# Shifted-window attention block followed by a top-two expert mixture

A Trainium2 kernel in raw Bass, and a series of changes to it. Each change is traced through the code, then its result is given.

The kernel runs 16 units through two normalizations, window attention with a residual, and a router that mixes the two best experts per token. One generator, `program`, gives every engine queue the same list of steps: a prologue, macro steps that each hold several units at different stages, a loop of two macro steps per trip, and a tail. Sync issues most of the copies, GpSimd centres and scales the norms and finishes the expert weights, Scalar does squares, exponentials and PSUM drains, Vector does reductions and elementwise steps, and Tensor does the products and transposes. Semaphores alone order the engines: the last instruction of a step usually raises one, and `upto` turns a unit and an index into the count to wait for. Most buffers exist once or twice, so a writer also waits for the last reader of the unit or step before.

## The inputs

The reference program's inputs, by name, type and shape:

~~~text
x: float32 [16, 56, 56, 32]
L0_conv_w_qkv: float32 [32, 96]
L0_conv_b_qkv: float32 [96]
L0_conv_w_proj: float32 [32, 32]
L0_conv_b_proj: float32 [32]
L0_conv_rel_table: float32 [169, 4]
L0_ffn_router_w: float32 [32, 8]
L0_ffn_router_b: float32 [8]
L0_ffn_expert_w: float32 [8, 32, 32]
L0_ffn_expert_b: float32 [8, 32]
~~~

## The kernel

This version passes the check below. Parts that the changes do not touch are left out, as marked.

~~~python
from contextlib import ExitStack
import numpy as np
import concourse.bass as bass
from concourse import mybir
F32 = mybir.dt.float32
F32R = mybir.dt.float32r
BF16 = mybir.dt.bfloat16
ALU = mybir.AluOpType
ACT = mybir.ActivationFunctionType
AX = mybir.AxisListType.X
IMAGES, SIDE, C = 16, 56, 32
WS, SHIFT, HEADS = 7, 3, 4
D = C // HEADS
SCALE = float(D) ** -0.5
N = WS * WS
E = 8
UNITS = 16
ROWS = 2 * SIDE
A = 4
Q = 16
TOK = A * WS
COLS = Q * N
HALF = COLS // 2
EVEN = N + 1
PAD = 64
SLOT = 32
HN = HEADS * N
GROUPS = 4
LN1_EPS, LN2_EPS = 1e-6, 1e-5
BELOW_ALL = -3.0e38
ROW_CUTS = ((0, 48), (48, 53), (53, 56))
COL_CUTS = ((0, 25), (25, 28))
TRANSFERS = 2 * len(ROW_CUTS) * len(COL_CUTS)
PRE_FILLS = 12
TOKEN_FILLS = 5
WEIGHT_FILLS = 19
AHEAD = 6
MIX_PRODUCTS = (5, 9, 13, 16)
SHIFT_STEP = 2
TOP2_STEPS = 22
PROBS_STEP = 15
GAP_STEP = 9
NORM1 = ("load", "norm1_center", "norm1_square", "norm1_scale")
PRE_ORDER = ("keep", "xt", "xt", "prepare", "qk", "qk", "qk", "qk", "place", "v", "v", "ob", "ob", "obt", "obt")
LATE = ("replicate", "wt", "mix", "mix_drain", "final", "store")
SIDE_TASKS = {
# ... lines 47 to 60 left out
PROLOGUE = tuple((0, name) for name in NORM1 + ("keep",)) + ((1, "load"),) + tuple(
# ... lines 62 to 64 left out
TAIL = ((0, 6), (1, 2), (0, 2), (1, 2), (0, 3), (1, 1), (0, 3), (1, 1), (0, 3), (1, 1), (0, 7), (1, 12), (2, 24))
class Unit:
    def __init__(self, n, slab, par, number=None):
        self.n, self.slab, self.par = n, slab, par
        self.number = number
    def has_before(self, back):
        return self.number is None or self.number >= back
    def has_after(self):
        return self.number is None or self.number < UNITS - 1
    def after(self):
        return Unit(self.n + 1, None, None)
    def before(self, back):
        return Unit(self.n - back, None, None)
def fixed(n):
    return Unit(n, n // 2, n % 2, n)
def in_loop(it, offset):
    return Unit(it * 2 + offset, it + offset // 2, offset % 2)
def macro_step(older, post, att, ahead, next_unit):
    def side(place):
        for name, i in SIDE_TASKS.get(place, ()):
            unit = (next_unit if name in NORM1 else ahead if name in PRE_ORDER else
                    older if name in LATE else post)
            if unit is not None:
                yield name, unit, i
# ... lines 89 to 114 left out
def program(eng):
    unit = [fixed(n) for n in range(UNITS)] + [None, None]
    seen = []
    for n, name in PROLOGUE:
        k = seen.count((n, name))
        seen.append((n, name))
        yield name, unit[n], k
        if name == "maximum" and k == 3:
            yield "split", unit[0], 0
    yield "shift", unit[0], 0
    yield from macro_step(None, None, *unit[0:3])
    yield from macro_step(None, *unit[0:4])
    yield from macro_step(*unit[0:5])
    yield from macro_step(*unit[1:6])
    with eng.Fori(0, (UNITS - 6) // 2) as it:
        near = [in_loop(it, 2 + k) for k in range(6)]
        yield from macro_step(*near[0:5])
        yield from macro_step(*near[1:6])
    yield from macro_step(*unit[UNITS - 4:UNITS + 1])
    yield from macro_step(*unit[UNITS - 3:UNITS + 2])
    tasks = [task for place in sorted(SIDE_TASKS) for task in SIDE_TASKS[place]]
    yield "spread_sums", unit[UNITS - 1], GROUPS - 1
    yield "invert", unit[UNITS - 1], 2 * GROUPS - 2
    yield "invert", unit[UNITS - 1], 2 * GROUPS - 1
    late = [task for task in tasks if task[0] in LATE]
    rest = [task for task in tasks if task[0] not in NORM1 + PRE_ORDER + LATE]
    chains = [[(name, unit[UNITS - 2], i) for name, i in late], [(name, unit[UNITS - 1], i) for name, i in rest],
              [(name, unit[UNITS - 1], i) for name, i in late]]
    for chain, count in TAIL:
        for _ in range(count):
            yield chains[chain].pop(0)
    assert not any(chains)
def shape_constants():
# ... lines 148 to 166 left out
    rank = np.tile(np.arange(E, 0, -1, dtype=np.float32), (128, 1))
# ... lines 168 to 172 left out
CONST_COLS = {"ident": 128, "mask": 4 * PAD, "rank": E}
CONST_BF16_COLS = {"identb": 128, "first3": 128, "shift_sel": 4 * 2 * 128, "weight_sel": E * 128}
WEIGHT_COLS = {"wq": 128, "wk": 128, "biases": 4, "wv": 4 * C, "w_proj_o": 2 * C, "w_proj_b": 4 * 128,
               "wr": A * E, "rb": E, "bv_raw": C, "eb_raw": 128, "we": 2 * C}
def side_by_side(parts, cols):
    whole = np.zeros((128, sum(cols.values())), np.float32)
    c0 = 0
    for name, n in cols.items():
        flat = parts[name].reshape(parts[name].shape[0], n)
        whole[:flat.shape[0], c0:c0 + n] = flat
        c0 += n
    return whole
# ... lines 185 to 214 left out
def metaformer_block(nc, x, weights, rel_table, consts, consts_bf16, out):
    with ExitStack() as ctx:
        def sb(name, shape, dt=F32):
            return ctx.enter_context(nc.sbuf_tensor(name, shape, dt))
        def bank(name):
            return ctx.enter_context(nc.psum_tensor(name, [128, 512], F32))
# ... lines 221 to 245 left out
        eb_rest = sb("eb_rest", [96, 128])
        eb = sb("eb", [96, 3, 128], BF16)
        bv_rest = sb("bv_rest", [3, C])
        bv_parts = sb("bv_parts", [3, 3, C], BF16)
        bv_rows = sb("bv_rows", [3, 2, C])
        bv = sb("bv", [128, Q, C], BF16)
        minus_half = sb("minus_half", [ROWS, TOK])
        xin = sb("xin", [ROWS, A, WS, C])
        x_kept = [sb(f"x_kept{i}", [ROWS, A, WS, C]) for i in range(2)]
        xc1 = sb("xc1", [ROWS, WS, A, C])
        sq = sb("sq", [ROWS, WS, A, C])
        st1 = sb("st1", [ROWS, 5, TOK])
        xt = sb("xt", [128, Q, WS, WS])
# ... lines 259 to 283 left out
        zt = sb("zt", [128, A, HALF])
        ps_max, ps_scores, ps_pv = bank("ps_max"), bank("ps_scores"), bank("ps_pv")
        ps_pre, ps_acc = bank("ps_pre"), bank("ps_acc")
        ps_token, ps_weight = bank("ps_token"), [bank(f"ps_weight{i}") for i in range(2)]
        per_unit = {
            "x_loaded": 16 * TRANSFERS, "x_kept_ready": 16, "out_stored": 16 * TRANSFERS,
            "sum1": 1, "mean1": 1, "centered1": 1, "squared1": 1, "sqsum1": 1, "var1": 1,
            "rstd1": 1, "normed1": 1,
            "sum2": 1, "mean2": 1, "centered2": 1, "squared2": 1, "sqsum2": 1, "var2": 1,
            "rstd2": 1, "normed2": 1,
            "pre_filled": PRE_FILLS, "pre_drained": PRE_FILLS,
            "q_placed": 16 * A * HEADS, "k_placed": 16 * A,
            "max_filled": Q, "max_taken": Q, "shift_rounded": GROUPS, "shift_split": GROUPS,
            "shift_turned": GROUPS, "shift_rows_ready": GROUPS,
            "scores_filled": Q, "probs_ready": Q, "pv_done": Q, "pv_drained": GROUPS,
            "sums_spread": GROUPS, "sums_inverted": 2 * GROUPS, "o_normed": 2 * GROUPS,
            "projected": 2, "y_drained": 2, "sum_drained": 2,
            "token_filled": TOKEN_FILLS, "token_drained": TOKEN_FILLS,
            "weight_filled": WEIGHT_FILLS, "weight_drained": WEIGHT_FILLS,
            "top2_step": TOP2_STEPS, "gap_exp": 1, "x4_first": 16 * A, "x4_ready": 16 * 3, "mixed": 4,
        }
        def sem(name):
            return ctx.enter_context(nc.semaphore(name))
        x_loaded = sem("x_loaded")
        x_kept_ready = sem("x_kept_ready")
        out_stored = sem("out_stored")
        sum1 = sem("sum1")
        mean1 = sem("mean1")
        centered1 = sem("centered1")
        squared1 = sem("squared1")
        sqsum1 = sem("sqsum1")
        var1 = sem("var1")
        rstd1 = sem("rstd1")
        normed1 = sem("normed1")
        sum2 = sem("sum2")
        mean2 = sem("mean2")
        centered2 = sem("centered2")
        squared2 = sem("squared2")
        sqsum2 = sem("sqsum2")
        var2 = sem("var2")
        rstd2 = sem("rstd2")
        normed2 = sem("normed2")
        pre_filled = sem("pre_filled")
        pre_drained = sem("pre_drained")
        q_placed = sem("q_placed")
        k_placed = sem("k_placed")
# ... lines 330 to 345 left out
        token_filled = sem("token_filled")
        token_drained = sem("token_drained")
        weight_filled = sem("weight_filled")
        weight_drained = sem("weight_drained")
        top2_step = sem("top2_step")
        gap_exp = sem("gap_exp")
        x4_first = sem("x4_first")
        x4_ready = sem("x4_ready")
        mixed = sem("mixed")
        zeroed = sem("zeroed")
        zeroed_even = sem("zeroed_even")
        zeroed_odd = sem("zeroed_odd")
        odd_v_zeroed = sem("odd_v_zeroed")
# ... lines 359 to 363 left out
        weights_ready = sem("weights_ready")
        def upto(name, unit, i=None):
            k = per_unit[name]
            return unit.n * k + (k if i is None else i + 1)
        def over(s, n):
            return s.unsqueeze(2).to_broadcast([s.shape[0], s.shape[1], n])
        def pieces(dram, tile, unit):
            view = tile.rearrange("p j k c -> p (j k) c")
            for b in range(2):
                for r0, r1 in ROW_CUTS:
                    for c0, c1 in COL_CUTS:
                        h = (r0 + SHIFT) % SIDE
                        w = (TOK * unit.par + c0 + SHIFT) % SIDE
                        yield (view[SIDE * b + r0:SIDE * b + r1, c0:c1, :],
                               dram[unit.slab * 2 + b, h:h + r1 - r0, w:w + c1 - c0, :])
        def rel_loads():
            line = (2 * WS - 1) * HEADS
            for g in range(2):
                for mj in range(WS):
                    row = PAD * g + mj * WS
                    yield (rel_raw[row:row + WS, :, :, :].rearrange("p i j h -> p i (j h)"),
                           bass.AP(rel_table.tensor, rel_table.offset + mj * HEADS, [[line, WS], [line, WS], [1, WS * HEADS]]))
        rel_list = list(rel_loads())
        def pre_bank(v, fill):
            return ps_token if v.number == 0 and fill % 2 else ps_pre
        def pre_free(v, fill):
            operands = (-1, -1, 1, 1, 1, 1, 1, 1, 7, 7, 9, 9)[fill]
            return max(operands, fill - 2) if v.number == 0 else fill - 1
        def max_bank(u, q):
            return ps_token if u.number == 0 and q < AHEAD and q % 2 else ps_max
        block = ctx.enter_context(nc.Block())
        @block.sync
        def _(sp):
            def load(v, _):
                if v.has_before(1):
                    sp.wait_ge(centered1, upto("centered1", v.before(1)))
                    sp.wait_ge(x_kept_ready, upto("x_kept_ready", v.before(1)))
                for tile, dram in pieces(x, xin, v):
                    sp.dma_start(tile, dram).then_inc(x_loaded, 16)
            def keep(v, _):
                sp.wait_ge(x_loaded, upto("x_loaded", v))
                if v.has_before(2):
                    sp.wait_ge(token_drained, upto("token_drained", v.before(2), 1))
                sp.dma_start(x_kept[v.par].rearrange("p j k c -> p (j k c)"),
                             xin.rearrange("p j k c -> p (j k c)")).then_inc(x_kept_ready, 16)
            def place(v, _):
                sp.wait_ge(pre_drained, upto("pre_drained", v, 5))
                if v.has_before(2):
                    sp.wait_ge(scores_filled, upto("scores_filled", v.before(2)))
                if v.number == 0:
                    sp.wait_ge(zeroed, 1)
                    sp.wait_ge(zeroed_even, 1)
                if v.number == 1:
                    sp.wait_ge(zeroed_odd, 1)
                for h in range(HEADS):
                    for a in range(A):
                        r = slice(C * a + D * h, C * a + D * h + D)
                        sp.dma_start(qbd[v.par][r, :, h, :], qp[r, :, :]).then_inc(q_placed, 16)
                for a in range(A):
                    r = slice(C * a, C * a + C)
                    sp.dma_start(kz[v.par][r, :, a, :], kp[r, :, :]).then_inc(k_placed, 16)
            def replicate(w, _):
                sp.wait_ge(token_drained, upto("token_drained", w, 3))
                if w.has_before(1):
                    sp.wait_ge(mixed, upto("mixed", w.before(1)))
                for a in range(A):
                    sp.dma_start(x4[0:C, a, :], x2t[C * a:C * a + C, :]).then_inc(x4_first, 16)
                sp.wait_ge(x4_first, upto("x4_first", w))
                for e in range(1, 4):
                    sp.dma_start(x4[C * e:C * e + C, :, :].rearrange("p a t -> p (a t)"),
                                 x4[0:C, :, :].rearrange("p a t -> p (a t)")).then_inc(x4_ready, 16)
            def store(w, _):
                sp.wait_ge(weight_drained, upto("weight_drained", w))
                for tile, dram in pieces(out, x2[w.par], w):
                    sp.dma_start(dram, tile).then_inc(out_stored, 16)
            for step, unit, i in program(sp):
                if step == "load":
                    load(unit, i)
                    if unit.number == 0:
                        sp.wait_ge(rel_zeroed, 1)
                        for dst, src in rel_list:
                            sp.dma_start(dst, src).then_inc(rel_loaded, 16)
                elif step == "keep":
                    keep(unit, i)
                elif step == "place":
                    place(unit, i)
                elif step == "replicate":
                    replicate(unit, i)
                elif step == "store":
                    store(unit, i)
            sp.wait_ge(out_stored, UNITS * per_unit["out_stored"])
        @block.gpsimd
        def _(pool):
            def norm1_center(v, _):
                pool.wait_ge(mean1, upto("mean1", v))
                if v.has_before(1):
                    pool.wait_ge(pre_filled, upto("pre_filled", v.before(1), 1))
                nc.gpsimd.tensor_tensor(
                    xc1[:, :, :, :], xin.rearrange("p j k c -> p k j c"),
                    st1[:, 1, :].rearrange("p (j k) -> p k j", j=A).unsqueeze(3).to_broadcast([ROWS, WS, A, C]),
                    ALU.add).then_inc(centered1, 1)
            def norm1_scale(v, _):
                pool.wait_ge(var1, upto("var1", v))
                nc.gpsimd.tensor_tensor(st1[:, 4, :], st1[:, 3, :], minus_half[:, :], ALU.pow).then_inc(rstd1, 1)
                pool.wait_ge(rstd1, upto("rstd1", v))
                pool.wait_ge(squared1, upto("squared1", v))
                xc = xc1[:, :, :, :].rearrange("p k j c -> p (k j) c")
                nc.gpsimd.tensor_tensor(xc, xc, over(st1[:, 4, :], C), ALU.mult).then_inc(normed1, 1)
            def norm2_center(w, _):
                pool.wait_ge(mean2, upto("mean2", w))
                if w.has_before(1):
                    pool.wait_ge(token_filled, upto("token_filled", w.before(1), 3))
                nc.gpsimd.tensor_tensor(
                    xc2[:, :, :, :], x2[w.par].rearrange("p j k c -> p k j c"),
                    st2[:, 1, :].rearrange("p (j k) -> p k j", j=A).unsqueeze(3).to_broadcast([ROWS, WS, A, C]),
                    ALU.add).then_inc(centered2, 1)
            def norm2_scale(w, _):
                pool.wait_ge(var2, upto("var2", w))
                nc.gpsimd.tensor_tensor(st2[:, 4, :], st2[:, 3, :], minus_half[:, :], ALU.pow).then_inc(rstd2, 1)
                pool.wait_ge(rstd2, upto("rstd2", w))
                pool.wait_ge(squared2, upto("squared2", w))
                xc = xc2[:, :, :, :].rearrange("p k j c -> p (k j) c")
                nc.gpsimd.tensor_tensor(xc, xc, over(st2[:, 4, :], C), ALU.mult).then_inc(normed2, 1)
            def invert(u, i):
                g, half = divmod(i, 2)
                quads = slice(2 * half, 2 * half + 2)
                pool.wait_ge(sums_inverted, upto("sums_inverted", u, i))
                if i == 0:
                    if u.has_before(1):
                        pool.wait_ge(projected, upto("projected", u.before(1), 1))
                nc.gpsimd.tensor_tensor(
                    on[:, :, 4 * g + 2 * half:4 * g + 2 * half + 2, :], oe[g % 2][:, quads, :, :].rearrange("p q s n -> p s q n"),
                    rz[g % 2][:, quads, :, :].rearrange("p q s n -> p s q n"), ALU.mult).then_inc(o_normed, 1)
            at = [0]
            def link(ins, w):
                ins.then_inc(top2_step, 1)
                pool.wait_ge(top2_step, upto("top2_step", w, at[0]))
                at[0] += 1
            def top2(w, i):
                tt = nc.gpsimd.tensor_tensor
                if i == 5:
                    at[0] = PROBS_STEP
                    pool.wait_ge(top2_step, upto("top2_step", w, PROBS_STEP - 1))
                    link(tt(pick1[:, :, :], pick1[:, :, :], over(top[:, 5, :], E), ALU.mult), w)
                    link(tt(pick2[:, :, :], pick2[:, :, :], over(top[:, 4, :], E), ALU.mult), w)
# ... lines 509 to 513 left out
                if i == 6:
                    if w.has_before(1):
                        pool.wait_ge(weight_filled, upto("weight_filled", w.before(1), 0))
                    link(tt(parts[0], view(pick1), view(pick2), ALU.add), w)
                    link(tt(rest, whole, parts[0], ALU.subtract), w)
                else:
                    link(tt(parts[1], whole, parts[0], ALU.subtract), w)
                    link(tt(parts[2], rest, parts[1], ALU.subtract), w)
                    assert at[0] == TOP2_STEPS, at[0]
            nc.gpsimd.memset(minus_half[:, :], -0.5)
            nc.gpsimd.memset(qbd[0][:, :, :, :], 0.0)
            nc.gpsimd.memset(kz[0][:, :, :, :], 0.0).then_inc(zeroed_even, 1)
            for step, unit, i in program(pool):
                if step == "norm1_center":
                    norm1_center(unit, i)
                elif step == "norm1_scale":
                    norm1_scale(unit, i)
                elif step == "norm2_center":
                    norm2_center(unit, i)
# ... lines 533 to 538 left out
                elif step == "place" and unit.number == 0:
                    nc.gpsimd.memset(qbd[1][:, :, :, :], 0.0)
                    nc.gpsimd.memset(kz[1][:, :, :, :], 0.0)
                    nc.gpsimd.memset(mr[1][:, :], 0.0).then_inc(zeroed_odd, 1)
        @block.scalar
        def _(act):
            def norm1_square(v, _):
                if v.has_before(3):
                    act.wait_ge(sqsum2, upto("sqsum2", v.before(3)))
                else:
                    if v.has_before(1):
                        act.wait_ge(sqsum1, upto("sqsum1", v.before(1)))
                act.wait_ge(centered1, upto("centered1", v))
                nc.scalar.activation(sq[:, :, :, :], xc1[:, :, :, :], ACT.Square).then_inc(squared1, 1)
            def norm2_square(w, _):
                if w.number is None or w.number + 2 < UNITS:
                    act.wait_ge(sqsum1, upto("sqsum1", Unit(w.n + 2, None, None)))
                else:
                    act.wait_ge(sqsum2, upto("sqsum2", w.before(1)))
                act.wait_ge(centered2, upto("centered2", w))
                nc.scalar.activation(sq[:, :, :, :], xc2[:, :, :, :], ACT.Square).then_inc(squared2, 1)
# ... lines 560 to 616 left out
                        act.wait_ge(scores_filled, upto("scores_filled", u.before(1), 4 * (g + 2) + 3))
                if u.number == 0 and g == 1:
                    act.wait_ge(zeroed_odd, 1)
                nc.scalar.copy(mr[g % 2][0:32, :], ps_scores[0:32, 0:HN // 2].bitcast(BF16)).then_inc(shift_rows_ready, 1)
            def exponentials(u, q):
                act.wait_ge(scores_filled, upto("scores_filled", u, q))
                nc.scalar.activation(pt[q % 2][:, :, :, :].rearrange("p s h n -> p (s h n)"),
                                          ps_scores[:, 0:2 * HN], ACT.Exp).then_inc(probs_ready, 1)
            def pv_drain(u, g):
                act.wait_ge(pv_done, upto("pv_done", u, 4 * g + 3))
                if g >= 2:
                    act.wait_ge(o_normed, upto("o_normed", u, 2 * (g - 2) + 1))
                else:
                    if u.has_before(1):
                        act.wait_ge(o_normed, upto("o_normed", u.before(1), 2 * (g + 2) + 1))
                nc.scalar.copy(oe[g % 2][:, :, :, :].rearrange("p q s n -> p (q s n)"), ps_pv[:, 0:HALF]).then_inc(pv_drained, 1)
            def y_drain(w, b):
                act.wait_ge(projected, upto("projected", w, b))
# ... lines 635 to 643 left out
            def x2t_drain(w, i):
                act.wait_ge(token_filled, upto("token_filled", w, 2 + i))
                if i == 0:
                    if w.has_before(1):
                        act.wait_ge(x4_ready, upto("x4_ready", w.before(1)))
                c0, c1 = (0, 4 * ROWS) if i == 0 else (4 * ROWS, COLS)
                nc.scalar.copy(x2t[:, c0:c1], ps_token[:, 0:c1 - c0]).then_inc(token_drained, 1)
            def top2_exp(w, _):
                act.wait_ge(top2_step, upto("top2_step", w, GAP_STEP))
                nc.scalar.activation(top[:, 3, :], top[:, 2, :], ACT.Exp).then_inc(gap_exp, 1)
            def wt_drain(w, _):
                act.wait_ge(weight_filled, upto("weight_filled", w, 0))
                nc.scalar.copy(wt[:, :], ps_weight[0][0:96, 0:COLS // 2].bitcast(BF16)).then_inc(weight_drained, 1)
            def mix_drain(w, half):
                act.wait_ge(mixed, upto("mixed", w, 2 * half + 1))
                if half == 0:
                    if w.has_after():
                        act.wait_ge(token_filled, upto("token_filled", w.after(), 1))
                    else:
                        act.wait_ge(weight_filled, upto("weight_filled", w.before(1)))
                nc.scalar.copy(ym[:, :, :].rearrange("p k r -> p (k r)")[:, HALF * half:HALF * half + HALF],
                                    ps_acc[:, 0:HALF]).then_inc(sum_drained, 1)
            act.dma_start(const_tile[:, :], consts).then_inc(consts_loaded, 16)
            act.dma_start(weight_tile[:, :], weights).then_inc(weights_loaded, 16)
            act.dma_start(const_bf16_tile[:, :], consts_bf16).then_inc(weights_loaded, 16)
            for step, unit, i in program(act):
                if step == "norm1_square":
                    norm1_square(unit, i)
                elif step == "norm2_square":
                    norm2_square(unit, i)
                elif step == "prepare" and unit.number == 0:
                    act.wait_ge(weights_ready, 1)
# ... lines 676 to 702 left out
        def _(dve):
            def norm1_center(v, _):
                dve.wait_ge(x_loaded, upto("x_loaded", v))
                if v.has_before(1):
                    dve.wait_ge(centered1, upto("centered1", v.before(1)))
                nc.vector.tensor_reduce(st1[:, 0, :], xin.rearrange("p j k c -> p (j k) c"), AX, ALU.add).then_inc(sum1, 1)
                dve.wait_ge(sum1, upto("sum1", v))
                nc.vector.tensor_scalar(st1[:, 1, :], st1[:, 0, :], -1.0 / C, None, ALU.mult).then_inc(mean1, 1)
            def norm1_scale(v, _):
                dve.wait_ge(squared1, upto("squared1", v))
                if v.has_before(1):
                    dve.wait_ge(normed1, upto("normed1", v.before(1)))
                nc.vector.tensor_reduce(st1[:, 2, :], sq[:, :, :, :].rearrange("p k j c -> p (k j) c"), AX, ALU.add).then_inc(sqsum1, 1)
                dve.wait_ge(sqsum1, upto("sqsum1", v))
                nc.vector.tensor_scalar(st1[:, 3, :], st1[:, 2, :], 1.0 / C, LN1_EPS, ALU.mult, ALU.add).then_inc(var1, 1)
            def norm2_center(w, _):
                dve.wait_ge(token_drained, upto("token_drained", w, 1))
                if w.has_before(1):
                    dve.wait_ge(centered2, upto("centered2", w.before(1)))
                nc.vector.tensor_reduce(st2[:, 0, :], x2[w.par].rearrange("p j k c -> p (j k) c"), AX, ALU.add).then_inc(sum2, 1)
                dve.wait_ge(sum2, upto("sum2", w))
                nc.vector.tensor_scalar(st2[:, 1, :], st2[:, 0, :], -1.0 / C, None, ALU.mult).then_inc(mean2, 1)
            def norm2_scale(w, _):
                dve.wait_ge(squared2, upto("squared2", w))
                if w.has_before(1):
                    dve.wait_ge(normed2, upto("normed2", w.before(1)))
                nc.vector.tensor_reduce(st2[:, 2, :], sq[:, :, :, :].rearrange("p k j c -> p (k j) c"), AX, ALU.add).then_inc(sqsum2, 1)
                dve.wait_ge(sqsum2, upto("sqsum2", w))
                nc.vector.tensor_scalar(st2[:, 3, :], st2[:, 2, :], 1.0 / C, LN2_EPS, ALU.mult, ALU.add).then_inc(var2, 1)
            def maximum(u, q):
                dve.wait_ge(max_filled, upto("max_filled", u, q))
                nc.vector.tensor_reduce(
                    mx[(q // 4) % 2][:, :, q % 4, :],
                    max_bank(u, q)[0:2 * N, 0:2 * A * EVEN].rearrange("p (s a m) -> p s a m", s=2, a=A)[:, :, :, 0:N], AX, ALU.max).then_inc(max_taken, 1)
            def split(u, g):
                m = mx[g % 2].rearrange("p s q a -> p s (q a)")
                hi, lo = ms[g % 2][:, :, 0, :], ms[g % 2][:, :, 1, :]
                dve.wait_ge(max_taken, upto("max_taken", u, 4 * g + 3))
                if g >= 2:
                    dve.wait_ge(shift_turned, upto("shift_turned", u, g - 2))
                else:
                    if u.has_before(1):
                        dve.wait_ge(shift_turned, upto("shift_turned", u.before(1), g + 2))
                nc.vector.tensor_scalar(hi, m, -1.0, None, ALU.mult).then_inc(shift_rounded, 1)
                dve.wait_ge(shift_rounded, upto("shift_rounded", u, g))
                nc.vector.scalar_tensor_tensor(out=lo, in0=m, scalar=-1.0, in1=hi, op0=ALU.mult,
                                                    op1=ALU.subtract).then_inc(shift_split, 1)
            def spread_sums(u, g):
                dve.wait_ge(pv_drained, upto("pv_drained", u, g))
                if g >= 2:
                    dve.wait_ge(o_normed, upto("o_normed", u, 2 * (g - 2) + 1))
                else:
                    if u.has_before(1):
                        dve.wait_ge(o_normed, upto("o_normed", u.before(1), 2 * (g + 2) + 1))
                nc.vector.memset(waited[:, :], 0.0)
                nc.vector.stream_shuffle(rz[g % 2][:, :, :, :].rearrange("p q s n -> p (q s n)"),
                                         oe[g % 2][:, :, :, :].rearrange("p q s n -> p (q s n)"),
                                         [16 + k % 16 for k in range(SLOT)]).then_inc(sums_spread, 1)
            def invert(u, i):
                g, half = divmod(i, 2)
                if half == 0:
                    dve.wait_ge(sums_spread, upto("sums_spread", u, g))
                sums = rz[g % 2][:, 2 * half:2 * half + 2, :, :].rearrange("p q s n -> p (q s n)")
                nc.vector.reciprocal(sums, sums).then_inc(sums_inverted, 1)
            def residual(w, i):
                dve.wait_ge(token_filled, upto("token_filled", w, i))
                if i == 0:
                    dve.wait_ge(x_kept_ready, upto("x_kept_ready", w))
                k0, k1 = (0, 4) if i == 0 else (4, 7)
                if i == 0:
                    if w.has_before(2):
                        dve.wait_ge(out_stored, upto("out_stored", w.before(2)))
                nc.vector.tensor_tensor(
                    x2[w.par][:, :, k0:k1, :].rearrange("p j k c -> p k j c"),
                    ps_token[0:ROWS, 0:(k1 - k0) * 128].rearrange("p (k j c) -> p k j c", j=A, c=C),
                    x_kept[w.par][:, :, k0:k1, :].rearrange("p j k c -> p k j c"), ALU.add).then_inc(token_drained, 1)
            def router(w, _):
                dve.wait_ge(token_filled, upto("token_filled", w, 4))
                nc.vector.tensor_tensor(
                    logits[:, :, :], ps_token[0:ROWS, 0:TOK * E].rearrange("p (t e) -> p t e", e=E),
                    rb[:, :].unsqueeze(1).to_broadcast([ROWS, TOK, E]), ALU.add).then_inc(token_drained, 1)
            at = [0]
            def link(ins, w):
                ins.then_inc(top2_step, 1)
                dve.wait_ge(top2_step, upto("top2_step", w, at[0]))
                at[0] += 1
            def at_largest(w, vals, m):
                link(nc.vector.tensor_reduce(top[:, m, :], vals, AX, ALU.max), w)
                link(nc.vector.tensor_tensor(tmp[:, :, :], vals, over(top[:, m, :], E), ALU.is_equal), w)
                link(nc.vector.tensor_tensor(tmp[:, :, :], tmp[:, :, :],
                                             rank[:, :].unsqueeze(1).to_broadcast([ROWS, TOK, E]), ALU.mult), w)
            def first_of_them(w, r, pick):
                link(nc.vector.tensor_reduce(top[:, r, :], tmp[:, :, :], AX, ALU.max), w)
                link(nc.vector.tensor_tensor(pick, tmp[:, :, :], over(top[:, r, :], E), ALU.is_equal), w)
            def top2(w, i):
                tt, V = nc.vector.tensor_tensor, nc.vector
                if i == 0:
                    at[0] = 0
                    dve.wait_ge(token_drained, upto("token_drained", w, 4))
                    if w.has_before(1):
                        dve.wait_ge(top2_step, upto("top2_step", w.before(1)))
                    at_largest(w, logits[:, :, :], 0)
                elif i == 1:
                    first_of_them(w, 7, pick1[:, :, :])
                    link(V.scalar_tensor_tensor(out=logits[:, :, :], in0=pick1[:, :, :], scalar=BELOW_ALL,
                                                in1=logits[:, :, :], op0=ALU.mult, op1=ALU.add), w)
                elif i == 2:
                    at_largest(w, logits[:, :, :], 1)
                    if w.has_before(1):
                        dve.wait_ge(gap_exp, upto("gap_exp", w.before(1)))
                    assert at[0] == GAP_STEP
                    link(tt(top[:, 2, :], top[:, 1, :], top[:, 0, :], ALU.subtract), w)
                elif i == 3:
                    first_of_them(w, 6, pick2[:, :, :])
                else:
                    dve.wait_ge(gap_exp, upto("gap_exp", w))
                    link(V.tensor_scalar(top[:, 4, :], top[:, 3, :], 1.0, None, ALU.add), w)
                    link(V.reciprocal(top[:, 5, :], top[:, 4, :]), w)
                    link(tt(top[:, 4, :], top[:, 3, :], top[:, 5, :], ALU.mult), w)
                    assert at[0] == PROBS_STEP
            def mix(w, i):
# ... lines 824 to 827 left out
                if i == 0:
                    dve.wait_ge(x4_ready, upto("x4_ready", w))
                if eh == 0 and half:
                    dve.wait_ge(mixed, upto("mixed", w, 0))
                elif eh == 0:
                    if w.has_before(1):
                        dve.wait_ge(mixed, upto("mixed", w.before(1), 2))
                tokens = x4[:, a, HALF * half:HALF * half + HALF]
                nc.vector.tensor_tensor(tokens if eh else zt[:, a, :], ps_weight[(1 + i) % 2][:, 0:HALF], tokens,
                                        ALU.mult).then_inc(weight_drained, 1)
            def final(w, i):
                dve.wait_ge(weight_filled, upto("weight_filled", w, 17 + i))
                k0, k1 = (0, 4) if i == 0 else (4, 7)
                tokens = x2[w.par][:, :, k0:k1, :].rearrange("p j k c -> p k j c")
                nc.vector.tensor_tensor(
                    tokens, ps_weight[(17 + i) % 2][0:ROWS, 0:(k1 - k0) * 128].rearrange("p (k j c) -> p k j c", j=A, c=C),
                    tokens, ALU.add).then_inc(weight_drained, 1)
            V = nc.vector
            def ones(buf):
                for g in range(2):
                    ins = V.memset(buf[PAD * g:PAD * g + N, :, :, :, 16 + D * g:16 + D * g + D].rearrange(
                        "p q s h t -> p (q s h) t"), 1.0)
                return ins
            count = [0]
            def chain(ins):
                ins.then_inc(weight_step, 1)
                count[0] += 1
                dve.wait_ge(weight_step, count[0])
# ... lines 856 to 923 left out
        def _(pe):
# ... lines 925 to 933 left out
            def qk(v, i):
                pe.wait_ge(pre_drained, upto("pre_drained", v, pre_free(v, 2 + i)))
                b = i % 2
                mm(pre_bank(v, 2 + i)[:, 0:HALF], (wq if i < 2 else wk)[:, :],
                        xt[:, 8 * b:8 * b + 8, :, :].rearrange("p q k i -> p (q k i)"), start=True, stop=True).then_inc(pre_filled, 1)
# ... lines 939 to 963 left out
            def ob_turn(v, i):
                pe.wait_ge(pre_drained, upto("pre_drained", v, pre_free(v, 10 + i)))
                for k in range(4):
                    ins = nc.tensor.transpose(pre_bank(v, 10 + i)[:, 128 * k:128 * k + 128],
                                              obs[:, 4 * i + k, :, :, :, :].rearrange("p b h s t -> p (b h s t)"),
                                              ident[:, :])
                ins.then_inc(pre_filled, 1)
            def max_scores(u, q):
                if u.number == 0 and q < AHEAD:
                    if q >= 2:
                        pe.wait_ge(max_taken, upto("max_taken", u, q - 2))
                    elif q == 1:
                        pe.wait_ge(pre_drained, upto("pre_drained", u))
                else:
                    pe.wait_ge(max_taken, upto("max_taken", u, q - 1))
                if q == 0:
                    pe.wait_ge(q_placed, upto("q_placed", u))
# ... lines 981 to 986 left out
            def shift_turn(u, g):
                pe.wait_ge(shift_split, upto("shift_split", u, g))
                for s in range(2):
                    ins = nc.tensor.transpose(
                        ps_scores[0:32, :].bitcast(BF16)[:, 2 * N * s:2 * N * s + 2 * N],
                        ms[g % 2][:, s, :, :].rearrange("p k r -> p (k r)"), identb[0:2 * N, 0:2 * N])
                ins.then_inc(shift_turned, 1)
            def scores(u, q):
                if q % 4 == SHIFT_STEP + 1:
                    if q + 1 < Q:
                        pe.wait_ge(shift_rows_ready, upto("shift_rows_ready", u, q // 4 + 1))
                    elif u.has_after():
                        pe.wait_ge(shift_rows_ready, upto("shift_rows_ready", u.after(), 0))
                elif q == 0:
                    pe.wait_ge(shift_rows_ready, upto("shift_rows_ready", u, 0))
                for p in range(2):
                    dst = ps_scores[:, HN * p:HN * p + HN]
                    mm(dst, shift_sel[:, q % 4, p, :], mr[(q // 4) % 2][:, :], start=True, stop=False)
                    ins = mm(dst, kz[u.par][:, q, 2 * p:2 * p + 2, :].rearrange("p a m -> p (a m)"),
                             qbd[u.par][:, q, :, :].rearrange("p h n -> p (h n)"), start=False, stop=True)
                ins.then_inc(scores_filled, 1)
            def pv(u, q):
                pe.wait_ge(probs_ready, upto("probs_ready", u, q))
                if q % 4 == 0:
                    if q // 4 or u.has_before(1):
                        pe.wait_ge(pv_drained, upto("pv_drained", u, q // 4 - 1))
                for p in range(2):
                    c0 = (2 * (q % 4) + p) * N
                    for h in range(HEADS):
                        ins = mm(ps_pv[SLOT * h:SLOT * h + SLOT, c0:c0 + N], vb[u.par][:, q, p, h, :],
                                 pt[q % 2][:, p, h, :], start=True, stop=True)
                ins.then_inc(pv_done, 1)
            def y(w, b):
                if b:
# ... lines 1021 to 1036 left out
            def turn_back(bank, i):
                for k in range(*((0, 4) if i == 0 else (4, 7))):
                    ins = nc.tensor.transpose(bank[0:ROWS, (k % 4) * 128:(k % 4) * 128 + 128], ym[:, k, :],
                                              ident[:, :])
                return ins
            def back(w, i):
                pe.wait_ge(y_drained, upto("y_drained", w))
                if i or w.has_before(1):
                    pe.wait_ge(token_drained, upto("token_drained", w, i - 1))
                turn_back(ps_token, i).then_inc(token_filled, 1)
            def x2t_turn(w, i):
                pe.wait_ge(token_drained, upto("token_drained", w, 1 + i))
                pe.wait_ge(normed2, upto("normed2", w))
                for k in range(*((0, 4) if i == 0 else (4, 7))):
                    ins = nc.tensor.transpose(ps_token[:, (k % 4) * ROWS:(k % 4) * ROWS + ROWS],
                                              xc2[:, k, :, :].rearrange("p j c -> p (j c)"), ident[0:ROWS, 0:ROWS])
                ins.then_inc(token_filled, 1)
            def router(w, _):
                pe.wait_ge(token_drained, upto("token_drained", w, 3))
                for k in range(WS):
                    ins = mm(ps_token[0:ROWS, 32 * k:32 * k + 32], x2t[:, ROWS * k:ROWS * k + ROWS],
                             wr[:, :, :].rearrange("p a e -> p (a e)"), start=True, stop=True)
                ins.then_inc(token_filled, 1)
# ... lines 1060 to 1096 left out
            def final(w, i):
                pe.wait_ge(sum_drained, upto("sum_drained", w))
                pe.wait_ge(weight_drained, upto("weight_drained", w, 15 + i))
                turn_back(ps_weight[(17 + i) % 2], i).then_inc(weight_filled, 1)
# ... lines 1101 to 1136 left out
def kernel(x, L0_conv_w_qkv, L0_conv_b_qkv, L0_conv_w_proj, L0_conv_b_proj, L0_conv_rel_table,
# ... lines 1138 to 1152 left out
    args = [nc.dram_tensor(name, a.shape, mybir.dt.from_np(a.dtype), kind="ExternalInput").ap()
            for name, a in arrays.items()]
    args.append(nc.dram_tensor("out", (IMAGES, SIDE, SIDE, C), F32, kind="ExternalOutput").ap())
# ... lines 1156 to 1158 left out
~~~

## The check

Each version is built for the chip and then run in the instruction-level simulator with its race detector on. The run must end, and the outputs must be finite and agree with the reference within bounds. A version can fail by a data race (a PSUM bank conflict among them), a semaphore race, a deadlock, NaN or inf, wrong values, a read of memory that it has not written, or a refusal by the build. The simulator fills memory that was never written with NaN and refuses most reads of bytes that still belong to an earlier tile.

## Change 1, to the kernel above

~~~diff
--- before.py
+++ after.py
@@ -455,6 +455,8 @@
         @block.gpsimd
         def _(pool):
             def norm1_center(v, _):
+                pool.wait_ge(sum1, upto("sum1", v))
+                nc.gpsimd.tensor_scalar(st1[:, 1, :], st1[:, 0, :], -1.0 / C, None, ALU.mult).then_inc(mean1, 1)
                 pool.wait_ge(mean1, upto("mean1", v))
                 if v.has_before(1):
                     pool.wait_ge(pre_filled, upto("pre_filled", v.before(1), 1))
@@ -463,6 +465,8 @@
                     st1[:, 1, :].rearrange("p (j k) -> p k j", j=A).unsqueeze(3).to_broadcast([ROWS, WS, A, C]),
                     ALU.add).then_inc(centered1, 1)
             def norm1_scale(v, _):
+                pool.wait_ge(sqsum1, upto("sqsum1", v))
+                nc.gpsimd.tensor_scalar(st1[:, 3, :], st1[:, 2, :], 1.0 / C, LN1_EPS, ALU.mult, ALU.add).then_inc(var1, 1)
                 pool.wait_ge(var1, upto("var1", v))
                 nc.gpsimd.tensor_tensor(st1[:, 4, :], st1[:, 3, :], minus_half[:, :], ALU.pow).then_inc(rstd1, 1)
                 pool.wait_ge(rstd1, upto("rstd1", v))
@@ -470,6 +474,8 @@
                 xc = xc1[:, :, :, :].rearrange("p k j c -> p (k j) c")
                 nc.gpsimd.tensor_tensor(xc, xc, over(st1[:, 4, :], C), ALU.mult).then_inc(normed1, 1)
             def norm2_center(w, _):
+                pool.wait_ge(sum2, upto("sum2", w))
+                nc.gpsimd.tensor_scalar(st2[:, 1, :], st2[:, 0, :], -1.0 / C, None, ALU.mult).then_inc(mean2, 1)
                 pool.wait_ge(mean2, upto("mean2", w))
                 if w.has_before(1):
                     pool.wait_ge(token_filled, upto("token_filled", w.before(1), 3))
@@ -478,6 +484,8 @@
                     st2[:, 1, :].rearrange("p (j k) -> p k j", j=A).unsqueeze(3).to_broadcast([ROWS, WS, A, C]),
                     ALU.add).then_inc(centered2, 1)
             def norm2_scale(w, _):
+                pool.wait_ge(sqsum2, upto("sqsum2", w))
+                nc.gpsimd.tensor_scalar(st2[:, 3, :], st2[:, 2, :], 1.0 / C, LN2_EPS, ALU.mult, ALU.add).then_inc(var2, 1)
                 pool.wait_ge(var2, upto("var2", w))
                 nc.gpsimd.tensor_tensor(st2[:, 4, :], st2[:, 3, :], minus_half[:, :], ALU.pow).then_inc(rstd2, 1)
                 pool.wait_ge(rstd2, upto("rstd2", w))
@@ -706,29 +714,21 @@
                 if v.has_before(1):
                     dve.wait_ge(centered1, upto("centered1", v.before(1)))
                 nc.vector.tensor_reduce(st1[:, 0, :], xin.rearrange("p j k c -> p (j k) c"), AX, ALU.add).then_inc(sum1, 1)
-                dve.wait_ge(sum1, upto("sum1", v))
-                nc.vector.tensor_scalar(st1[:, 1, :], st1[:, 0, :], -1.0 / C, None, ALU.mult).then_inc(mean1, 1)
             def norm1_scale(v, _):
                 dve.wait_ge(squared1, upto("squared1", v))
                 if v.has_before(1):
                     dve.wait_ge(normed1, upto("normed1", v.before(1)))
                 nc.vector.tensor_reduce(st1[:, 2, :], sq[:, :, :, :].rearrange("p k j c -> p (k j) c"), AX, ALU.add).then_inc(sqsum1, 1)
-                dve.wait_ge(sqsum1, upto("sqsum1", v))
-                nc.vector.tensor_scalar(st1[:, 3, :], st1[:, 2, :], 1.0 / C, LN1_EPS, ALU.mult, ALU.add).then_inc(var1, 1)
             def norm2_center(w, _):
                 dve.wait_ge(token_drained, upto("token_drained", w, 1))
                 if w.has_before(1):
                     dve.wait_ge(centered2, upto("centered2", w.before(1)))
                 nc.vector.tensor_reduce(st2[:, 0, :], x2[w.par].rearrange("p j k c -> p (j k) c"), AX, ALU.add).then_inc(sum2, 1)
-                dve.wait_ge(sum2, upto("sum2", w))
-                nc.vector.tensor_scalar(st2[:, 1, :], st2[:, 0, :], -1.0 / C, None, ALU.mult).then_inc(mean2, 1)
             def norm2_scale(w, _):
                 dve.wait_ge(squared2, upto("squared2", w))
                 if w.has_before(1):
                     dve.wait_ge(normed2, upto("normed2", w.before(1)))
                 nc.vector.tensor_reduce(st2[:, 2, :], sq[:, :, :, :].rearrange("p k j c -> p (k j) c"), AX, ALU.add).then_inc(sqsum2, 1)
-                dve.wait_ge(sqsum2, upto("sqsum2", w))
-                nc.vector.tensor_scalar(st2[:, 3, :], st2[:, 2, :], 1.0 / C, LN2_EPS, ALU.mult, ALU.add).then_inc(var2, 1)
             def maximum(u, q):
                 dve.wait_ge(max_filled, upto("max_filled", u, q))
                 nc.vector.tensor_reduce(
~~~

The change moves the small mean and variance `tensor_scalar` steps of both norms from the Vector queue to the GpSimd queue, behind waits on `sum1`, `sqsum1`, `sum2` and `sqsum2`. Two things are to be checked: whether each `st1` and `st2` row is rewritten only after its last reader has finished, and whether `mean1`, `var1`, `mean2` and `var2` each still rise exactly once per unit.

The `tensor_reduce` into `st1[:, 0, :]` still waits for `centered1` of the unit before. That semaphore comes from a GpSimd add issued behind the wait on `mean1`, so it covers row 0's new reader. The add is also row 1's last reader, and row 1 is rewritten only behind the next `sum1`, which follows that `centered1`. The reduce into row 2 waits for `normed1` of the unit before; ahead of that multiply stand waits on `var1` and `rstd1`, so the readers of rows 2 and 3 have finished. The multiply is row 4's last reader, and rows 3 and 4 are rewritten behind the next `sqsum1`. For `st2`, `centered2` guards `sum2` and `normed2` guards `sqsum2` in the same lines.

Four Vector `tensor_scalar` lines go and four GpSimd lines come, each with one `then_inc(..., 1)`. `per_unit` is 1, so `upto` asks for n + 1 after exactly n + 1 rises. GpSimd already waited here for `mean1` and `var1`, which stood behind the same sums, so no circle is added.

Verdict: it passes the check.

Result: the version passed the check.

## Change 2, on top of change 1

~~~diff
--- before.py
+++ after.py
@@ -719,21 +719,27 @@
                 if v.has_before(1):
                     dve.wait_ge(normed1, upto("normed1", v.before(1)))
                 nc.vector.tensor_reduce(st1[:, 2, :], sq[:, :, :, :].rearrange("p k j c -> p (k j) c"), AX, ALU.add).then_inc(sqsum1, 1)
+                dve.wait_ge(sqsum1, upto("sqsum1", v))
+                nc.vector.tensor_scalar(st1[:, 3, :], st1[:, 2, :], 1.0 / C, LN1_EPS, ALU.mult, ALU.add).then_inc(var1, 1)
             def norm2_center(w, _):
                 dve.wait_ge(token_drained, upto("token_drained", w, 1))
                 if w.has_before(1):
                     dve.wait_ge(centered2, upto("centered2", w.before(1)))
                 nc.vector.tensor_reduce(st2[:, 0, :], x2[w.par].rearrange("p j k c -> p (j k) c"), AX, ALU.add).then_inc(sum2, 1)
+                dve.wait_ge(sum2, upto("sum2", w))
+                nc.vector.tensor_scalar(st2[:, 1, :], st2[:, 0, :], -1.0 / C, None, ALU.mult).then_inc(mean2, 1)
             def norm2_scale(w, _):
                 dve.wait_ge(squared2, upto("squared2", w))
                 if w.has_before(1):
                     dve.wait_ge(normed2, upto("normed2", w.before(1)))
                 nc.vector.tensor_reduce(st2[:, 2, :], sq[:, :, :, :].rearrange("p k j c -> p (k j) c"), AX, ALU.add).then_inc(sqsum2, 1)
+                dve.wait_ge(sqsum2, upto("sqsum2", w))
+                nc.vector.tensor_scalar(st2[:, 3, :], st2[:, 2, :], 1.0 / C, LN2_EPS, ALU.mult, ALU.add).then_inc(var2, 1)
             def maximum(u, q):
                 dve.wait_ge(max_filled, upto("max_filled", u, q))
                 nc.vector.tensor_reduce(
                     mx[(q // 4) % 2][:, :, q % 4, :],
-                    max_bank(u, q)[0:2 * N, 0:2 * A * EVEN].rearrange("p (s a m) -> p s a m", s=2, a=A)[:, :, :, 0:N], AX, ALU.max).then_inc(max_taken, 1)
+                    ps_max[0:2 * N, 0:2 * A * EVEN].rearrange("p (s a m) -> p s a m", s=2, a=A)[:, :, :, 0:N], AX, ALU.max).then_inc(max_taken, 1)
             def split(u, g):
                 m = mx[g % 2].rearrange("p s q a -> p s (q a)")
                 hi, lo = ms[g % 2][:, :, 0, :], ms[g % 2][:, :, 1, :]
@@ -760,8 +766,7 @@
                                          [16 + k % 16 for k in range(SLOT)]).then_inc(sums_spread, 1)
             def invert(u, i):
                 g, half = divmod(i, 2)
-                if half == 0:
-                    dve.wait_ge(sums_spread, upto("sums_spread", u, g))
+                dve.wait_ge(sums_spread, upto("sums_spread", u, g))
                 sums = rz[g % 2][:, 2 * half:2 * half + 2, :, :].rearrange("p q s n -> p (q s n)")
                 nc.vector.reciprocal(sums, sums).then_inc(sums_inverted, 1)
             def residual(w, i):
~~~

The change restores the Vector `tensor_scalar` steps that raise `var1`, `mean2` and `var2`, has `maximum` read `ps_max` directly, and makes the `sums_spread` wait unconditional. Two things are to be checked: whether `var1`, `mean2` and `var2` each rise once per unit from one ordered writer, and whether `maximum` reads the bank that `max_scores` filled for every `u` and `q`.

For unit 0, Vector's `norm1_scale` raises `sqsum1`, waits for it, and issues the restored `tensor_scalar` into `st1[:, 3, :]`. In the version it starts from, GpSimd's `norm1_scale` already waits for `sqsum1` and writes `st1[:, 3, :]` with the same formula, and the diff leaves that line in. Both writes pass the one gate `sqsum1` >= 1. The next wait on `var1` stands on GpSimd behind its own write, so neither writer waits for the other: two unordered writes to one row.

The counts break too. `var1` rises twice per unit while `upto` counts one, so unit 0 can leave it at 2 and unit 1's wait before the `pow` is met before row 3 is rewritten. `mean2` and `var2` are doubled in the same way.

The second place holds another fault. `max_bank` names `ps_token` for unit 0 at q = 1, 3 and 5, where `max_scores` does not wait for `max_taken` of q − 1, yet `maximum` now always reads `ps_max`. It is met later, because `PROLOGUE` opens with unit 0's `NORM1` steps. The race on `st1` comes first.

Verdict: it fails with a data race.

Result: the version failed with a data race.

~~~text
RaceCondition: Single-core race (core 0)
WRITE(st1) without proper synchronization with prior op WRITE(st1) which is DVE instruction #11, but this WRITE is only synchronized with DVE instructions through #10.
Prior Instruction I-2681 : DVE TensorScalarPtr wait:S[sqsum1]>=1 out=[dt.float32@st1_set+84:[[140, 112], [1, 28]]] in=[dt.float32@st1_set+56:[[140, 112], [1, 28]], 0.03125, 0.000001] op0=AluOpType.mult reverse0=False op1=AluOpType.add reverse1=False apply_transpose=False is_tensor_scalar_addr=False is_scalar_tensor_tensor=False is_tensor_tensor_scan=False negate_second_output=False  update:S[var1]++1
[cut]
~~~

## Change 3, on top of change 1

~~~diff
--- before.py
+++ after.py
@@ -249,7 +249,8 @@
         bv_parts = sb("bv_parts", [3, 3, C], BF16)
         bv_rows = sb("bv_rows", [3, 2, C])
         bv = sb("bv", [128, Q, C], BF16)
-        minus_half = sb("minus_half", [ROWS, TOK])
+        minus_half, minus_1_c, plus_1_c, eps1, eps2 = (
+            sb(n, [ROWS, TOK]) for n in ("minus_half", "minus_1_c", "plus_1_c", "eps1", "eps2"))
         xin = sb("xin", [ROWS, A, WS, C])
         x_kept = [sb(f"x_kept{i}", [ROWS, A, WS, C]) for i in range(2)]
         xc1 = sb("xc1", [ROWS, WS, A, C])
@@ -287,9 +288,9 @@
         ps_token, ps_weight = bank("ps_token"), [bank(f"ps_weight{i}") for i in range(2)]
         per_unit = {
             "x_loaded": 16 * TRANSFERS, "x_kept_ready": 16, "out_stored": 16 * TRANSFERS,
-            "sum1": 1, "mean1": 1, "centered1": 1, "squared1": 1, "sqsum1": 1, "var1": 1,
+            "sum1": 1, "mean1": 1, "centered1": 1, "squared1": 1, "sqsum1": 1, "meansq1": 1, "var1": 1,
             "rstd1": 1, "normed1": 1,
-            "sum2": 1, "mean2": 1, "centered2": 1, "squared2": 1, "sqsum2": 1, "var2": 1,
+            "sum2": 1, "mean2": 1, "centered2": 1, "squared2": 1, "sqsum2": 1, "meansq2": 1, "var2": 1,
             "rstd2": 1, "normed2": 1,
             "pre_filled": PRE_FILLS, "pre_drained": PRE_FILLS,
             "q_placed": 16 * A * HEADS, "k_placed": 16 * A,
@@ -312,6 +313,7 @@
         centered1 = sem("centered1")
         squared1 = sem("squared1")
         sqsum1 = sem("sqsum1")
+        meansq1 = sem("meansq1")
         var1 = sem("var1")
         rstd1 = sem("rstd1")
         normed1 = sem("normed1")
@@ -320,6 +322,7 @@
         centered2 = sem("centered2")
         squared2 = sem("squared2")
         sqsum2 = sem("sqsum2")
+        meansq2 = sem("meansq2")
         var2 = sem("var2")
         rstd2 = sem("rstd2")
         normed2 = sem("normed2")
@@ -475,7 +478,7 @@
                 nc.gpsimd.tensor_tensor(xc, xc, over(st1[:, 4, :], C), ALU.mult).then_inc(normed1, 1)
             def norm2_center(w, _):
                 pool.wait_ge(sum2, upto("sum2", w))
-                nc.gpsimd.tensor_scalar(st2[:, 1, :], st2[:, 0, :], -1.0 / C, None, ALU.mult).then_inc(mean2, 1)
+                nc.gpsimd.tensor_tensor(st2[:, 1, :], st2[:, 0, :], minus_1_c[:, :], ALU.mult).then_inc(mean2, 1)
                 pool.wait_ge(mean2, upto("mean2", w))
                 if w.has_before(1):
                     pool.wait_ge(token_filled, upto("token_filled", w.before(1), 3))
@@ -485,7 +488,9 @@
                     ALU.add).then_inc(centered2, 1)
             def norm2_scale(w, _):
                 pool.wait_ge(sqsum2, upto("sqsum2", w))
-                nc.gpsimd.tensor_scalar(st2[:, 3, :], st2[:, 2, :], 1.0 / C, LN2_EPS, ALU.mult, ALU.add).then_inc(var2, 1)
+                nc.gpsimd.tensor_tensor(st2[:, 3, :], st2[:, 2, :], plus_1_c[:, :], ALU.mult).then_inc(meansq2, 1)
+                pool.wait_ge(meansq2, upto("meansq2", w))
+                nc.gpsimd.tensor_tensor(st2[:, 3, :], st2[:, 3, :], eps2[:, :], ALU.add).then_inc(var2, 1)
                 pool.wait_ge(var2, upto("var2", w))
                 nc.gpsimd.tensor_tensor(st2[:, 4, :], st2[:, 3, :], minus_half[:, :], ALU.pow).then_inc(rstd2, 1)
                 pool.wait_ge(rstd2, upto("rstd2", w))
@@ -528,9 +533,12 @@
                     link(tt(parts[1], whole, parts[0], ALU.subtract), w)
                     link(tt(parts[2], rest, parts[1], ALU.subtract), w)
                     assert at[0] == TOP2_STEPS, at[0]
-            nc.gpsimd.memset(minus_half[:, :], -0.5)
+            for tile, value in ((minus_half, -0.5), (minus_1_c, -1.0 / C), (plus_1_c, 1.0 / C), (eps1, LN1_EPS),
+                                (eps2, LN2_EPS)):
+                nc.gpsimd.memset(tile[:, :], value)
             nc.gpsimd.memset(qbd[0][:, :, :, :], 0.0)
             nc.gpsimd.memset(kz[0][:, :, :, :], 0.0).then_inc(zeroed_even, 1)
+            pool.wait_ge(zeroed_even, 1)
             for step, unit, i in program(pool):
                 if step == "norm1_center":
                     norm1_center(unit, i)
~~~

The change replaces the second norm's GpSimd `tensor_scalar` steps by `tensor_tensor` steps on memset constant tiles, adds `meansq2`, and makes GpSimd wait on `zeroed_even` before its program. Two things are to be checked: whether every constant tile is completely written before its first read, and whether `meansq2` orders the two steps on `st2[:, 3, :]` in every unit.

GpSimd issues seven memsets: the five constant tiles, `qbd[0]`, then `kz[0]`, which alone carries `then_inc(zeroed_even, 1)`. The new `pool.wait_ge(zeroed_even, 1)` stands between them and the first step of `program`. The Trainium skill's GPSIMD Engine Reference says that a core takes up its next instruction once its share of the current one is finished, and that an instruction completes only when all eight cores are done. Completion of the seventh memset therefore covers the six before it, and `minus_1_c`, `plus_1_c`, `eps2` and `minus_half` are whole before any step reads them. The memsets wait for nothing, so the wait always ends.

In `norm2_scale` the multiply writes `st2[:, 3, :]` and raises `meansq2`; the wait asks for w + 1, and this line gives one rise per unit. Only then does the add rewrite row 3 in place and raise `var2`, for which the `pow` waits. The next unit's multiply stands behind `sqsum2`, which Vector raises only after `normed2` of this unit, and that follows the wait on `rstd2`. Row 3 has one ordered chain.

Verdict: it passes the check.

Result: the version passed the check.

## Change 4, on top of change 3

~~~diff
--- before.py
+++ after.py
@@ -459,7 +459,7 @@
         def _(pool):
             def norm1_center(v, _):
                 pool.wait_ge(sum1, upto("sum1", v))
-                nc.gpsimd.tensor_scalar(st1[:, 1, :], st1[:, 0, :], -1.0 / C, None, ALU.mult).then_inc(mean1, 1)
+                nc.gpsimd.tensor_tensor(st1[:, 1, :], st1[:, 0, :], minus_1_c[:, :], ALU.mult).then_inc(mean1, 1)
                 pool.wait_ge(mean1, upto("mean1", v))
                 if v.has_before(1):
                     pool.wait_ge(pre_filled, upto("pre_filled", v.before(1), 1))
@@ -469,7 +469,9 @@
                     ALU.add).then_inc(centered1, 1)
             def norm1_scale(v, _):
                 pool.wait_ge(sqsum1, upto("sqsum1", v))
-                nc.gpsimd.tensor_scalar(st1[:, 3, :], st1[:, 2, :], 1.0 / C, LN1_EPS, ALU.mult, ALU.add).then_inc(var1, 1)
+                nc.gpsimd.tensor_tensor(st1[:, 3, :], st1[:, 2, :], plus_1_c[:, :], ALU.mult).then_inc(meansq1, 1)
+                pool.wait_ge(meansq1, upto("meansq1", v))
+                nc.gpsimd.tensor_tensor(st1[:, 3, :], st1[:, 3, :], eps1[:, :], ALU.add).then_inc(var1, 1)
                 pool.wait_ge(var1, upto("var1", v))
                 nc.gpsimd.tensor_tensor(st1[:, 4, :], st1[:, 3, :], minus_half[:, :], ALU.pow).then_inc(rstd1, 1)
                 pool.wait_ge(rstd1, upto("rstd1", v))
@@ -538,7 +540,6 @@
                 nc.gpsimd.memset(tile[:, :], value)
             nc.gpsimd.memset(qbd[0][:, :, :, :], 0.0)
             nc.gpsimd.memset(kz[0][:, :, :, :], 0.0).then_inc(zeroed_even, 1)
-            pool.wait_ge(zeroed_even, 1)
             for step, unit, i in program(pool):
                 if step == "norm1_center":
                     norm1_center(unit, i)
~~~

The change gives the first norm's GpSimd steps the same `tensor_tensor` form on constant tiles, with `meansq1` between the two variance steps, and removes the GpSimd wait on `zeroed_even`. Two things are to be checked: whether `meansq1` orders the two steps on `st1[:, 3, :]` in every unit, and whether the memset of `minus_1_c` is ordered before its first read in `norm1_center`.

In `norm1_scale` the multiply writes `st1[:, 3, :]` and raises `meansq1` once per unit; the wait asks for v + 1, then the add rewrites the row and raises `var1`, for which the `pow` waits. The next unit's multiply stands behind `sqsum1`, which follows this unit's `normed1`, so the first place holds.

GpSimd's memset of `minus_1_c` raises no semaphore; the only increment among the memsets ahead of `program` is `zeroed_even` on `kz[0]`, and its GpSimd wait is gone. The first step on this queue for unit 0, `norm1_center`, waits for `sum1` >= 1 and then reads `minus_1_c`. `sum1` comes from Vector's `tensor_reduce`, whose waits for unit 0 reduce to `x_loaded`, raised by Sync's loads. Nothing on that path waits for a GpSimd instruction, so the read follows the memset in issue order alone: a data race on `minus_1_c`.

The stale read that the Trainium skill's GPSIMD Engine Reference measured is between different cores. Here each core reads back its own 16 partitions, so the broken rule is the simulator's demand for a completion wait.

Verdict: it fails with a data race.

Result: the version failed with a data race.

~~~text
RaceCondition: Single-core race (core 0)
READ(minus_1_c) without proper synchronization with prior op WRITE(minus_1_c) which is Pool instruction #6, but this READ is only synchronized with Pool instructions through #4.
Prior Instruction I-860 :  PL Memset out=[dt.float32@minus_1_c_set:[[28, 112], [1, 28]]] mode=Const constant=3170893824 
Current Instruction I-867 :  PL TensorTensor wait:S[sum1]>=1 out=[dt.float32@st1_set+28:[[140, 112], [1, 28]]] in=[dt.float32@st1_set:[[140, 112], [1, 28]], dt.float32@minus_1_c_set:[[28, 112], [1, 28]]] op=AluOpType.mult  update:S[mean1]++1
~~~
